# A change to a kernel

A Trainium2 kernel in raw Bass. Each change is traced through the code before it is run; then its result is given, and at the end why.

## The inputs

From the reference program:

~~~python
kernel_name = 'mk_decoder_preln_d2_seqx_r8_1dfb91'
~~~

The reference program's inputs, by name, type and shape:

~~~text
x: float32 [8, 128, 128]
ctx_1024: float32 [8, 128, 128]
mask_Bx1xSxS2_ik1: int32 [8, 1, 128, 128]
L0_attn_W_in: float32 [128, 128]
L0_attn_W_val: float32 [128, 128]
L0_attn_W_q: float32 [128, 128]
L0_attn_W_mix: float32 [4, 128]
L0_attn_W_rout: float32 [128, 128]
L0_attn_W_up: float32 [128, 128]
L0_attn_W_gate: float32 [128, 128]
L0_attn_W_down: float32 [128, 128]
L0_attn_logit_decay: float32 [4, 32]
L0_attn_initial_state: float32 [4, 32]
L0_xattn_Wq: float32 [128, 128]
L0_xattn_bq: float32 [128]
L0_xattn_Wk: float32 [128, 128]
L0_xattn_bk: float32 [128]
L0_xattn_Wv: float32 [128, 128]
L0_xattn_bv: float32 [128]
L0_xattn_Wo: float32 [128, 128]
L0_xattn_bo: float32 [128]
L0_ffn_router_w: float32 [16, 128]
L0_ffn_bias: float32 [16]
L0_ffn_gate_w: float32 [16, 128, 128]
L0_ffn_up_w: float32 [16, 128, 128]
L0_ffn_down_w: float32 [16, 128, 128]
L0_ffn_sh_gate_w: float32 [128, 256]
L0_ffn_sh_up_w: float32 [128, 256]
L0_ffn_sh_down_w: float32 [256, 128]
L1_attn_lt_w_in: float32 [384, 128]
L1_attn_lt_b_in: float32 [384]
L1_attn_lt_w_out: float32 [128, 128]
L1_attn_lt_b_out: float32 [128]
L1_attn_st_w_in: float32 [384, 128]
L1_attn_st_b_in: float32 [384]
L1_attn_st_w_out: float32 [128, 128]
L1_attn_st_b_out: float32 [128]
L1_attn_protos: float32 [8, 128]
L1_attn_fus_w: float32 [128, 256]
L1_attn_fus_b: float32 [128]
L1_ffn_centroids: float32 [8, 128]
L1_ffn_W1: float32 [8, 128, 512]
L1_ffn_b1: float32 [8, 512]
L1_ffn_W2: float32 [8, 512, 128]
L1_ffn_b2: float32 [8, 128]
~~~

## The kernel

This version passes the check below. Parts that the changes do not touch are left out, as marked.

~~~python
from contextlib import ExitStack
import concourse.bass as bass
from concourse import mybir
F32 = mybir.dt.float32
F16 = mybir.dt.float16
BF16 = mybir.dt.bfloat16
I32 = mybir.dt.int32
ALU = mybir.AluOpType
ACT = mybir.ActivationFunctionType
X = mybir.AxisListType.X
B, S, D = 8, 128, 128
H, HD = 16, 8
G, J = 4, 4
SLOT = 32
SPLIT_ROWS = 24
BITS = 6
MAX_SCALE = 256.0
BIG = float(2 ** 100)
# ... lines 19 to 25 left out
SEGS = 8
# ... lines 27 to 30 left out
        self.kind, self.i, self.n, self.norm = kind, i, n, norm
def one(ap):
    return ap.rearrange("p a n -> p (a n)")
def program(nc, A, out):
    ctx = ExitStack()
    with ctx:
        def sb(name, shape, dt=F32):
            return ctx.enter_context(nc.sbuf_tensor(name, shape, dt))
# ... lines 39 to 43 left out
        xn = sb("xn", [128, B, D])
        xnT_all = sb("xnT_all", [128, B * S])
        xnT = sb("xnT", [128, 2 * S])
# ... lines 47 to 52 left out
        ident_h = sb("ident_h", [128, 128], F16)
# ... lines 54 to 60 left out
        wb = sb("wb", [128, 6 * D])
        wd = sb("wd", [128, 10 * D + SEGS])
# ... lines 63 to 77 left out
        mix_rep = sb("mix_rep", [128, B, D])
        ctxT = sb("ctxT", [128, 2, 2, S])
        ctx_tok = sb("ctx_tok", [128, 2, 2, D])
        mask_in = sb("mask_in", [128, 2, 2, S], I32)
# ... lines 82 to 89 stand in the diff
        ones_pad = sb("ones_pad", [128, 160])
        qkT = sb("qkT", [128, 2, 8, S], F16)
        qmT = sb("qmT", [128, 2, G, S], F16)
# ... lines 93 to 98 stand in the diff
        longT = sb("longT", [128, 2, S])
        short = sb("short", [128, 2, D])
        shortT = sb("shortT", [128, 2, S])
        lone = sb("lone", [128, 2, 2])
        lone_x = sb("lone_x", [128, 2, D])
        seg_m = sb("seg_m", [128, 2, 4])
        seg_c = sb("seg_c", [128, 2, SEGS])
        onehot = sb("onehot", [128, 2, SEGS], F16)
        seg_cnt = sb("seg_cnt", [128, 2, SEGS])
        seg_code = sb("seg_code", [128, 2, 2 * BITS, SEGS])
        seg_bits = sb("seg_bits", [128, 2, 2 * BITS])
        masked = sb("masked", [128, 2, S])
        mask_any = sb("mask_any", [128, 2, 2])
        mask_b = sb("mask_b", [128, 2, 2, S], BF16)
        rstd_any = sb("rstd_any", [128, B])
        sg = sb("sg", [128, B, E0])
        sg_b = sb("sg_b", [128, B, E0])
        pairs = sb("pairs", [128, B * 4, 6])
        grp = sb("grp", [128, B, 4])
# ... lines 118 to 146 left out
        sc = [pb("sc0", 1024), pb("sc1", 1024)]
        bk4, bk5, bk6, bk7 = (pb(f"bk{n}", 512) for n in (4, 5, 6, 7))
        bk7h = bk7[:, :].bitcast(F16)
# ... lines 150 to 154 left out
        own = lambda a: a.rearrange("p (i c) -> p i c", c=40)[:, :, 0:HD]
        ld_x, ld_wa, ld_wb, ld_const = (sem(n) for n in ("ld_x", "ld_wa", "ld_wb", "ld_const"))
        ld_ctx_t, ld_ctx, ld_mask = ([sem(f"{n}_{k}") for k in "ab"] for n in ("ld_ctx_t", "ld_ctx", "ld_mask"))
# ... lines 158 to 162 left out
        ln_stats, ln_step, xn_done, xnT_ps, xnT_sb, x_done, x_end = (
            sem(n) for n in ("ln_stats", "ln_step", "xn_done", "xnT_ps", "xnT_sb", "x_done", "x_end"))
        (a_mix_ps, a_mix, a_mixT, a_sub, a_exp, a_proj, a_sig, a_silu, a_upd, a_scan, a_upg, a_qs, a_rs, a_read,
         a_out) = (
            sem("a_" + n) for n in ("mix_ps", "mix", "mixT", "sub", "exp", "proj", "sig", "silu", "upd", "scan",
                                    "upg", "qs", "rs", "read", "out"))
        qk_ps, v_ps, rope_m, rope_rd, qkv_sb, v_sb = (
            sem(n) for n in ("qk_ps", "v_ps", "rope_m", "rope_rd", "qkv_sb", "v_sb"))
        u_hi, u_lo, u_stack_ps, u_qkT, u_s, u_max, u_mhi, u_m, u_qm_ps, u_qmT = (
            sem("u_" + n) for n in ("hi", "lo", "stack_ps", "qkT", "s", "max", "mhi", "m", "qm_ps", "qmT"))
# ... lines 173 to 182 stand in the diff
        c_whi, c_wlo, c_gu, c_silu, c_act, c_ghi, c_glo, c_y, c_acc = (
            sem("c_" + n) for n in ("whi", "wlo", "gu", "silu", "act", "ghi", "glo", "y", "acc"))
        f_whi, f_wlo, f_h, f_gelu, f_hi_d, f_hi_a, f_lo, f_y, f_acc = (
            sem("f_" + n) for n in ("whi", "wlo", "h", "gelu", "hi_d", "hi_a", "lo", "y", "acc"))
        XN_B, XN_C, XN_D, XN_F = 8, 16, 24, 40
# ... lines 188 to 192 left out
        UNITS_D = 8
        KIND = {"cross": 0, "long": 0, "segment": 1, "given": 2}
        OUT_B = 4
        OUT_D = 6
        def cross(i):
            return Pair("cross", i, 2 * i, i)
        def long(j):
            return Pair("long", j, UNITS_D + 4 * j, j)
        def segment(j):
            return Pair("segment", j, UNITS_D + 2 + 4 * j, None)
        def given(j):
            return Pair("given", j, UNITS_D + 2 * B + 2 * j, B // 2 + j)
        def slot_of(p):
            return (4 if p.kind == "given" else 0) + 2 * (p.i % 2)
        def place(n):
# ... lines 208 to 215 stand in the diff
            return qkv[:, s, 0:D], qkv[:, s, D:2 * D], qkv[:, s, 2 * D:]
        def attention_b(stage):
# ... lines 218 to 222 left out
        def attention_de(stage):
# ... lines 224 to 226 left out
            at = lambda t: order[t] if 0 <= t < count else None
# ... lines 228 to 233 left out
        B_QK, B_V, B_O = 0, 512, 640
# ... lines 235 to 239 left out
        def _(sp):
# ... lines 241 to 246 left out
            sp.dma_start(wb[:, :], A["wb"]).then_inc(ld_wb, 16)
# ... lines 248 to 288 left out
        def _(pool):
# ... lines 290 to 304 left out
            pool.memset(k_stack[:, :, :], 0.0).then_inc(ready, 1)
# ... lines 306 to 325 left out
            heads = lambda a: a.rearrange("p (h c) -> p h c", c=HD)
            def copy_values(p, s):
                n = p.n + s
                _, _, v = parts(p, s)
                if p.kind == "cross":
                    pool.wait_ge(v_sb, n + 1)
                elif p.kind == "given":
                    pool.wait_ge(ld_ctx[p.i % 2], 16 * (p.i // 2) + 16)
                else:
                    pool.wait_ge(qkv_sb, n + 1 - UNITS_D)
                if n >= 2:
                    pool.wait_ge(u_av, n - 1)
# ... lines 338 to 348 stand in the diff
            def finish_norm(nxt):
                at = slot_of(nxt)
                rsqrt((LN_B if nxt.kind == "cross" else LN_D) + nxt.norm, 2, at=at)
                if nxt.kind == "given":
                    pool.wait_ge(e_any, 3 * nxt.i + 3)
                    pool.tensor_tensor(rstd_any[:, at:at + 2], rstd[:, at:at + 2], mask_any[:, :, 1], ALU.mult)\
                        .then_inc(e_q, 1)
            def stage(r, p, q, nxt=None, late=None, ahead=None, last=None):
# ... lines 357 to 367 stand in the diff
                    weights1_low(0, 0)
                    weights1_low(1, 1)
# ... lines 370 to 376 stand in the diff
                pool.wait_ge(c_ghi, n + 1)
                pool.tensor_tensor(gated_lo[:, k % DEPTH, :], gated[:, k % DEPTH, :], gated_hi[:, k % DEPTH, :],
# ... lines 379 to 402 left out
        def _(act):
            def evac_xT(dst, src, count):
                act.wait_ge(xnT_ps, count)
                act.activation(dst, src, ACT.Copy).then_inc(xnT_sb, 1)
# ... lines 407 to 427 left out
            def weights_high(e, count, slot):
# ... lines 429 to 432 left out
                act.activation(w0_hi[:, slot, :], w0[:, slot, :], ACT.Copy).then_inc(c_whi, 1)
            def weights1_high(e, count, slot):
# ... lines 435 to 437 left out
                act.activation(w1_hi[:, slot, :], w1[:, slot, 0:1024], ACT.Copy).then_inc(f_whi, 1)
            for e in range(DEPTH):
                weights_high(e, 1, e)
            def exp(n, half):
                act.wait_ge(u_st, 2 * n + 2 - half)
                act.activation(probs[:, n % 2, half, :], sc[half][:, :], ACT.Exp, scale=HD ** -0.5).then_inc(u_exp, 1)
            def values_in(r, s):
# ... lines 445 to 451 stand in the diff
                act.activation(qkv[:, s, :], bk5[:, 0:384], ACT.Copy).then_inc(qkv_sb, 1)
            def stacks(n, s):
                act.wait_ge(u_stack_ps, n + 1)
                act.activation(qkT[:, s, :, :].rearrange("p a b -> p (a b)"), bk7h, ACT.Copy).then_inc(u_qkT, 1)
            def stacks_m(n, s):
                act.wait_ge(u_qm_ps, n + 1)
# ... lines 458 to 465 stand in the diff
                if r and r.kind == "cross":
                    values_in(r, 0)
                if late:
                    act.wait_ge(d_shT_ps, late.i + 1)
                    act.activation(shortT[:, :, :].rearrange("p s t -> p (s t)"), bk4[:, 0:256], ACT.Copy)\
# ... lines 471 to 494 stand in the diff
                    weights1_high(0, 1, 0)
                    weights1_high(1, 1, 1)
# ... lines 497 to 503 left out
            def gated_high(n, k):
                act.wait_ge(c_act, n + 1)
                act.activation(gated_hi[:, k % DEPTH, :], gated[:, k % DEPTH, :], ACT.Copy).then_inc(c_ghi, 1)
# ... lines 507 to 558 left out
        def _(pe):
# ... lines 560 to 564 left out
            def add_bias(dst, at, width):
                pe.matmul(dst, ones_h[:, :], bias[:, at:at + width], start=True, stop=True)
# ... lines 567 to 608 left out
            def stack_T(p, s):
                n = p.n + s
                pe.wait_ge(u_lo, n + 1)
                if n >= 2:
# ... lines 613 to 623 stand in the diff
                wide = dst.rearrange("p (g q) -> p g q", g=G)
                if swap:
                    pe.matmul(wide, mask, ident_b[:, :].unsqueeze(1).to_broadcast([128, G, S]), start=True, stop=True)
                else:
                    pe.matmul(wide, ident_b[:, :], mask.unsqueeze(1).to_broadcast([128, G, S]), start=True, stop=True)
            def heads(p, s, half, rows, stationary, moving, swap):
                mask = p.kind == "given"
                if mask:
                    for jj in range(2):
                        mask_pass(sc[half][:, jj * 512:(jj + 1) * 512], mask_b[:, p.i % 2, s, :], swap)
                for g in range(G):
                    for jj in range(2):
                        r = slice(32 * (2 * half + jj), 32 * (2 * half + jj) + rows)
                        mm = pe.matmul(sc[half][:, jj * 512 + g * 128:jj * 512 + (g + 1) * 128],
                                       stationary(r, g), moving(r, g), start=not mask, stop=True,
                                       skip_group_check=mask)
                return mm
            def scores(p, s, half):
                n = p.n + s
                rows = SPLIT_ROWS + BITS if p.kind == "segment" else SPLIT_ROWS
# ... lines 644 to 649 stand in the diff
                    pe.wait_ge(u_exp, 2 * n - 1)
                heads(p, s, half, rows, lambda r, g: qkT[r, s, g, :], lambda r, g: qkT[r, s, 4 + g, :],
                      False).then_inc(u_s, 1)
            def scores_T(q, s, half, more):
                n = q.n + s
                pe.wait_ge(u_qmT, n + 1)
                if half == 0 and more:
                    pe.wait_ge(u_max, 2 * n + 3)
# ... lines 658 to 669 stand in the diff
                for i in (2 * half + 1, 2 * half):
                    for g in range(G):
                        c = slice((i % 2 * G + g) * 128, (i % 2 * G + g + 1) * 128)
# ... lines 673 to 687 stand in the diff
                if half == 0:
                    mm.then_inc(u_av, 1)
            def normed(r):
                if r.kind == "cross":
                    if r.i:
                        pe.wait_ge(rope_rd, r.n)
                    transposes(bk5[:, 0:256], XN_B + r.n, 2, at=slot_of(r))
                else:
                    if r.i:
                        pe.wait_ge(qkv_sb, 4 * r.i)
                    transposes(bk5[:, 0:256], XN_D + 2 * r.norm, 2, at=slot_of(r))
            def inputs(r, s, q):
                if r.kind == "cross":
                    pe.wait_ge(ld_ctx_t[r.i % 2], 16 * (r.i // 2) + 16)
                    pe.wait_ge(xnT_sb, XT_B + r.i + 1)
                    if s == 1:
                        pe.wait_ge(rope_rd, r.n + 1)
                    context = ctxT[:, r.i % 2, s, :]
                    add_bias(bk5[:, :], B_QK, 512)
                    out_q = bk5[:, :].rearrange("p (a b c) -> p a b c", a=2, b=2)
                    for k, lhs in enumerate((xnT[:, s * S:(s + 1) * S], context)):
                        mm = pe.matmul(out_q[:, :, k, :], lhs,
# ... lines 710 to 722 stand in the diff
                    if s == 1 or r.kind == "segment":
                        pe.wait_ge(qkv_sb, r.n + s - UNITS_D)
# ... lines 725 to 747 stand in the diff
                        pe.wait_ge(x_end, q.i)
                    for s in range(2):
                        mm = pe.transpose(bk4[:, 256 + 128 * s:384 + 128 * s], aoT[:, 2, s, :], ident[:, :])
                    mm.then_inc(given_ps, 1)
                if q.kind == "cross":
                    pe.wait_ge(x_done, 2 + q.i)
                    for s in range(2):
                        dst = bk4[:, 256 + 128 * s:384 + 128 * s]
                        add_bias(dst, B_O, 128)
                        mm = pe.matmul(dst, aoT[:, 0, s, :], wb[:, 5 * D:], start=False, stop=True,
                                       skip_group_check=True)
                    mm.then_inc(o_ps, 1)
            def late_projections(late, r):
# ... lines 761 to 767 stand in the diff
                    dst = bk4[:, 256 + 128 * s:384 + 128 * s]
                    add_bias(dst, B_STO, 128)
                    mm = pe.matmul(dst, aoT[:, 1, s, :], wd[:, 7 * D:8 * D], start=False, stop=True,
                                   skip_group_check=True)
                mm.then_inc(d_short_ps, 1)
            def late_transposes(late):
                pe.wait_ge(d_short, late.i + 1)
                pe.wait_ge(d_long, late.i + 1)
                for s in range(2):
                    mm = pe.transpose(bk4[:, 128 * s:128 * s + 128], short[:, s, :], ident[:, :])
                mm.then_inc(d_shT_ps, 1)
            def late_fusion(late):
                pe.wait_ge(d_shT, late.i + 1)
                for s in range(2):
                    dst = bk4[:, 256 + 128 * s:384 + 128 * s]
                    add_bias(dst, B_FUS, 128)
                    pe.matmul(dst, longT[:, s, :], wd[:, 8 * D:9 * D], start=False, stop=False,
                              skip_group_check=True)
                    mm = pe.matmul(dst, shortT[:, s, :], wd[:, 9 * D:10 * D], start=False, stop=True,
# ... lines 787 to 840 stand in the diff
            pe.wait_ge(made, 4)
# ... lines 842 to 911 left out
            def mixed(n, k, first):
# ... lines 913 to 917 left out
                for b in range(HALF):
                    t = slice(b * 128, (b + 1) * 128)
                    dst = (bk4, bk5)[h][:, t]
                    for fc in range(FC1):
                        c = slice(512 + fc * 128, 512 + (fc + 1) * 128)
                        pe.matmul(dst, hid_hi[:, h, fc, t], w1_hi[:, slot, c], start=b == 0 and fc == 0, stop=False,
                                  skip_group_check=True)
                        pe.matmul(dst, hid_hi[:, h, fc, t], w1_lo[:, slot, c], start=False, stop=False,
                                  skip_group_check=True)
# ... lines 927 to 969 left out
        def _(dve):
# ... lines 971 to 1024 left out
            for h in range(2):
                t = slice(h * 512, (h + 1) * 512)
                dve.wait_ge(a_silu, h + 1)
                dve.tensor_tensor(cand[:, t], cand[:, t], wg[:, t], ALU.mult).then_inc(a_upd, 1)
            for h in range(2):
# ... lines 1030 to 1037 left out
                dve.tensor_tensor(wg[:, t], (bank_a, bank_b)[h], states[:, t], ALU.mult).then_inc(a_qs, 1)
                dve.wait_ge(a_proj, 9 + h)
                dve.wait_ge(a_silu, 3 + h)
                dve.tensor_tensor(local_gate[:, t], (bank_c, bank_d)[h], local_gate[:, t], ALU.mult).then_inc(a_upg, 1)
                dve.wait_ge(a_mixT, 1)
                dve.wait_ge(a_rs, h + 1)
                dve.tensor_tensor(states[:, t], (bk6, bk7)[h][:, :], wg[:, t], ALU.mult).then_inc(a_read, 1)
            for h in range(2):
                xs = x_all[:, HALF * h:HALF * (h + 1), :].rearrange("p b d -> p (b d)")
                dve.wait_ge(a_out, h + 1)
                dve.tensor_tensor(xs, (bk4, bk5)[h][:, :], xs, ALU.add).then_inc(x_done, 1)
                if h == 0:
# ... lines 1050 to 1072 stand in the diff
                dve.wait_ge(u_mhi, n + 1)
                dve.scalar_tensor_tensor(slots[:, :, :, top + 1], m, -1.0 / MAX_SCALE, slots[:, :, :, top],
                                         ALU.mult, ALU.subtract).then_inc(u_m, 1)
            def normalise(q, s):
# ... lines 1077 to 1084 left out
                dve.tensor_tensor(aoT[:, KIND[q.kind], s, :], AV, inv_sum[:, s, :], ALU.mult).then_inc(u_norm, 1)
            def rotate(p, s):
# ... lines 1087 to 1097 stand in the diff
                each = lambda a: a.unsqueeze(2).to_broadcast([128, 2, SEGS])
# ... lines 1099 to 1111 stand in the diff
                code = small[:, 24:].rearrange("p (c e) -> p c e", e=SEGS)
                for s in range(2):
# ... lines 1114 to 1146 stand in the diff
                if i:
                    dve.wait_ge(e_mask, i)
                dve.tensor_scalar(masked[:, :, :], mask_in[:, i % 2, :, :], 0, None, ALU.is_equal).then_inc(e_any, 1)
                dve.wait_ge(e_any, 3 * i + 1)
# ... lines 1151 to 1163 stand in the diff
                    dve.wait_ge(o_ps, q.i + 1)
                    dve.tensor_tensor(both(q.i), at, both(q.i), ALU.add).then_inc(x_done, 1)
                elif q.kind == "given":
                    dve.wait_ge(given_ps, q.i + 1)
                    dve.tensor_tensor(both(q.i), at, both(q.i), ALU.add).then_inc(x_end, 1)
                elif q.kind == "segment":
                    dve.wait_ge(o_ps, OUT_B + q.i + 1)
# ... lines 1171 to 1176 stand in the diff
                op.then_inc(d_short, 1)
            def low_part(ffn, h):
                t = slice(h * 512, (h + 1) * 512)
                dve.wait_ge(x_hi, X_HI[ffn] + h + 1)
# ... lines 1181 to 1200 stand in the diff
                    dve.wait_ge(x_done, OUT_D + nxt.i + 1)
                norm_stats(2 * nxt.i, 2, (LN_B if nxt.kind == "cross" else LN_D) + nxt.norm, at=slot_of(nxt))
            def stage(r, p, q, nxt=None, late=None, ahead=None, last=None):
                if p:
# ... lines 1205 to 1219 stand in the diff
                    if ahead == LN_C:
                        dve.wait_ge(x_done, 4)
# ... lines 1222 to 1227 left out
                    maxima(p, 1, 0)
                if late:
# ... lines 1230 to 1235 stand in the diff
                    norm_apply(0, 4, ahead, at=4)
                if nxt and late:
                    start_norm(nxt)
                if nxt:
                    at, scale = slot_of(nxt), rstd
                    if nxt.kind == "given":
# ... lines 1242 to 1257 stand in the diff
                    if last == LN_C:
                        dve.wait_ge(x_done, 5)
# ... lines 1260 to 1267 left out
            dve.wait_ge(x_done, 2 + B // 2)
# ... lines 1269 to 1276 left out
            def top(k, values, rest, width):
# ... lines 1278 to 1310 left out
            def route_groups():
                other = grp[:, :, :].unsqueeze(2).to_broadcast([128, B, 4, 4])
                own = grp[:, :, :].unsqueeze(3).to_broadcast([128, B, 4, 4])
# ... lines 1314 to 1467 left out
~~~

## The check

Each version is built for the chip and then run in the instruction-level simulator with its race detector on. The run must end, and the outputs must be finite and agree with the reference within bounds. A version can fail by a data race, a semaphore race, a deadlock, NaN or inf, wrong values, a read of memory that it has not written, or a refusal by the build. The simulator fills memory that was never written with NaN and refuses most reads of bytes that still belong to an earlier tile.

## Change 1, to the kernel above

~~~diff
--- before.py
+++ after.py
@@ -82,8 +82,6 @@
         qkv = sb("qkv", [128, 2, 3 * D])
         rope_c = sb("rope_c", [128, 2, 2 * D])
         rope_s = sb("rope_s", [128, 2, 2 * D])
-        q_stack = sb("q_stack", [128, 2, H * SLOT], F16)
-        k_stack = sb("k_stack", [128, 2, H * SLOT], F16)
         q_seg = sb("q_seg", [128, 2, H * SLOT], F16)
         k_seg = sb("k_seg", [128, 2, H * SLOT], F16)
         v_pad = sb("v_pad", [128, 2, G, 160])
@@ -93,6 +91,7 @@
         smax = sb("smax", [128, 2, H])
         probs = sb("probs", [128, 2, 2, 1024])
         p_hi = sb("p_hi", [128, 2, 2, 1024], F16)
+        q_stack, k_stack = (p_hi[:, k, :, :].rearrange("p h (n c) -> p (h n) c", c=H * SLOT) for k in range(2))
         p_lo = sb("p_lo", [128, 2, 2, 1024], F16)
         inv_sum = sb("inv_sum", [128, 2, S])
         aoT = sb("aoT", [128, 3, 2, S])
@@ -173,10 +172,10 @@
         u_st, u_exp, u_vpad, u_av, u_rsum, u_norm = (
             sem("u_" + n) for n in ("st", "exp", "vpad", "av", "rsum", "norm"))
         o_ps, given_ps = (sem(n) for n in ("o_ps", "given_ps"))
-        (d_seg_ps, d_onehot, d_bits_m, d_bits, d_cnt_ps, d_long, d_short_ps, d_lx, d_short, d_shT_ps,
+        (d_seg_ps, d_onehot, d_bits_m, d_bits, d_cnt_ps, d_long, d_short_ps, d_lx, d_alone, d_short, d_shT_ps,
          d_shT, e_mask, e_q, e_any) = (
             sem(n) for n in ("d_seg_ps", "d_onehot", "d_bits_m", "d_bits", "d_cnt_ps", "d_long",
-                             "d_short_ps", "d_lx", "d_short", "d_shT_ps", "d_shT", "e_mask", "e_q", "e_any"))
+                             "d_short_ps", "d_lx", "d_alone", "d_short", "d_shT_ps", "d_shT", "e_mask", "e_q", "e_any"))
         r_ps, r_low, r_exp, r_gates, gT_ps, gT_sb, b2_ps, chained = (
             sem(n) for n in ("r_ps", "r_low", "r_exp", "r_gates", "gT_ps", "gT_sb", "b2_ps", "chained"))
         x_hi, x_lo = sem("x_hi"), sem("x_lo")
@@ -208,8 +207,11 @@
             return (n % 2, n // 2) if n < 4 else (n // 2, n % 2)
         def last_of_half(n):
             return max((m for m in range(n) if place(m)[1] == place(n)[1]), default=None)
-        def stacks_of(p):
-            return (q_seg, k_seg, SPLIT_ROWS + BITS) if p.kind == "segment" else (q_stack, k_stack, SPLIT_ROWS)
+        def stacks_of(p, s):
+            if p.kind == "segment":
+                return q_seg[:, s, :], k_seg[:, s, :], SPLIT_ROWS + BITS
+            at = 2 * (p.i % 2) + s
+            return q_stack[:, at, :], k_stack[:, at, :], SPLIT_ROWS
         def parts(p, s):
             if p.kind == "given":
                 return xn[:, slot_of(p) + s, :], ctx_tok[:, p.i % 2, s, :], ctx_tok[:, p.i % 2, s, :]
@@ -338,11 +340,59 @@
                 pool.sem_inc(wait_held_p, 1)
                 pool.tensor_copy(v_pad[:, s, :, :].rearrange("p g (i c) -> p g i c", c=40)[:, :, :, 0:HD],
                                  v.rearrange("p (g i c) -> p g i c", g=G, c=HD)).then_inc(u_vpad, 1)
+            def split_high(p, s):
+                n = p.n + s
+                q, k, _ = parts(p, s)
+                q_all, k_all, _ = stacks_of(p, s)
+                qs = q_all.rearrange("p (h a c) -> p h a c", a=4, c=HD)
+                ks = k_all.rearrange("p (h a c) -> p h a c", a=4, c=HD)
+                twice = lambda a: heads(a).unsqueeze(2).to_broadcast([128, H, 2, HD])
+                if p.kind == "cross":
+                    pool.wait_ge(rope_rd, n + 1)
+                    pool.tensor_tensor(qkv[:, s, 0:2 * D], rope_c[:, s, :], rope_s[:, s, :], ALU.add).then_inc(rope_m, 1)
+                    pool.wait_ge(rope_m, n + 1)
+                elif p.kind == "given":
+                    pool.wait_ge(ld_ctx[p.i % 2], 16 * (p.i // 2) + 16)
+                    pool.wait_ge(xn_done, XN_D + 2 * p.norm + s + 1)
+                else:
+                    pool.wait_ge(qkv_sb, n + 1 - UNITS_D)
+                if n >= 4:
+                    pool.wait_ge(u_qm_ps, n - 3)
+                pool.tensor_copy(qs[:, :, 0:2, :], twice(q))
+                pool.tensor_copy(ks[:, :, 0:3:2, :], twice(k)).then_inc(u_hi, 1)
+            def segment_rows(p):
+                pool.wait_ge(d_bits_m, p.i + 1)
+                if p.i:
+                    pool.wait_ge(u_qm_ps, p.n - 2)
+                for k, stack in enumerate((q_seg, k_seg)):
+                    for s in range(2):
+                        row = stack[:, s, :].rearrange("p (h c) -> p h c", c=SLOT)[:, :, SPLIT_ROWS:SPLIT_ROWS + BITS]
+                        op = pool.tensor_copy(row, seg_bits[:, s:s + 1, k * BITS:(k + 1) * BITS]
+                                             .to_broadcast([128, H, BITS]))
+                op.then_inc(d_bits, 1)
+            def alone(p):
+                i = p.i
+                pool.wait_ge(d_lx, 7 * i + 7)
+                if i:
+                    pool.wait_ge(d_short, i)
+                pool.tensor_scalar(lone[:, :, 0], seg_m[:, :, 2], 1.0, None, ALU.is_equal)
+                pool.tensor_scalar(lone[:, :, 1], seg_m[:, :, 2], 1.0, None, ALU.is_gt).then_inc(d_alone, 1)
+                pool.wait_ge(d_alone, 2 * i + 1)
+                for s in range(2):
+                    op = pool.tensor_scalar(lone_x[:, s, :], xn[:, slot_of(p) + s, :], lone[:, s, 0:1], None, ALU.mult)
+                op.then_inc(d_alone, 1)
+            def inputs_given(p):
+                i = p.i
+                pool.wait_ge(e_any, 3 * i + 3)
+                for s in range(2):
+                    op = pool.tensor_scalar(mask_b[:, i % 2, s, :], masked[:, s, :], mask_any[:, s, 1:2], -BIG, ALU.mult,
+                                            ALU.mult)
+                op.then_inc(e_mask, 1)
             def split_low(r, s):
-                q_all, k_all, _ = stacks_of(r)
+                q_all, k_all, _ = stacks_of(r, s)
                 qq, kk, _ = parts(r, s)
-                qs = q_all[:, s, :].rearrange("p (h c) -> p h c", c=SLOT)
-                ks = k_all[:, s, :].rearrange("p (h c) -> p h c", c=SLOT)
+                qs = q_all.rearrange("p (h c) -> p h c", c=SLOT)
+                ks = k_all.rearrange("p (h c) -> p h c", c=SLOT)
                 pool.wait_ge(u_hi, r.n + s + 1)
                 pool.tensor_tensor(qs[:, :, 16:24], heads(qq), qs[:, :, 0:8], ALU.subtract)
                 pool.tensor_tensor(ks[:, :, 8:16], heads(kk), ks[:, :, 0:8], ALU.subtract).then_inc(u_lo, 1)
@@ -357,11 +407,16 @@
                 if p:
                     copy_values(p, 0)
                 if r:
+                    if r.kind == "segment":
+                        segment_rows(r)
+                    split_high(r, 0)
                     split_low(r, 0)
                 if nxt and not late:
                     finish_norm(nxt)
                 if p:
                     copy_values(p, 1)
+                if r and r.kind == "given":
+                    inputs_given(r)
                 if ahead:
                     rsqrt(ahead, 4, at=4)
                 if ahead == LN_F:
@@ -370,7 +425,10 @@
                 if nxt and late:
                     finish_norm(nxt)
                 if r:
+                    split_high(r, 1)
                     split_low(r, 1)
+                if r and r.kind == "segment":
+                    alone(r)
             rsqrt(LN_B, 2)
             attention_b(stage)
             def gated_low(n, k):
@@ -445,7 +503,7 @@
                 if r.n >= 2:
                     act.wait_ge(u_vpad, r.n - 1 + s)
                 act.wait_ge(v_ps, r.n + s + 1)
-                act.activation(qkv[:, s, 2 * D:], bk6[:, 384:512], ACT.Copy).then_inc(v_sb, 1)
+                act.activation(qkv[:, s, 2 * D:], bk4[:, 0:128], ACT.Copy).then_inc(v_sb, 1)
             def inputs(r, s):
                 act.wait_ge(u_vpad, r.n - 1 + s)
                 act.wait_ge(qk_ps, r.n + s + 1)
@@ -458,8 +516,13 @@
                 act.activation(qmT[:, s, :, :].rearrange("p a b -> p (a b)"), bk7h[:, 0:512], ACT.Copy)\
                    .then_inc(u_qmT, 1)
             def stage(r, p, q, nxt=None, late=None, ahead=None, last=None):
+                own = r and r.kind in ("long", "segment")
                 if r and r.kind in ("cross", "long"):
                     evac_xT(xnT[:, :], bk5[:, 0:256], (XT_B if r.kind == "cross" else XT_D) + r.i + 1)
+                if q:
+                    stacks_m(q.n + 1, 1)
+                if own:
+                    inputs(r, 0)
                 if q:
                     exp(q.n + 1, 1)
                     exp(q.n + 1, 0)
@@ -471,24 +534,20 @@
                        .then_inc(d_shT, 1)
                 if p:
                     stacks(p.n + 1, 1)
-                if r and r.kind in ("long", "segment"):
-                    inputs(r, 0)
-                if p:
                     stacks_m(p.n, 0)
+                if own:
+                    inputs(r, 1)
+                if p:
                     exp(p.n, 1)
                     exp(p.n, 0)
+                if r and r.kind == "cross":
+                    values_in(r, 1)
                 if r:
-                    if r.kind == "cross":
-                        values_in(r, 1)
                     stacks(r.n, 0)
-                    if r.kind in ("long", "segment"):
-                        inputs(r, 1)
                 if q and q.kind == "segment":
                     act.wait_ge(d_short_ps, q.i + 1)
                     act.activation(longT[:, :, :].rearrange("p s t -> p (s t)"), bk4[:, 0:256], ACT.Identity,
                                    bias=lt_bo[:, 0:1]).then_inc(d_long, 1)
-                if p:
-                    stacks_m(p.n + 1, 1)
                 if ahead:
                     evac_parts(ahead, 0)
                 if ahead == LN_F:
@@ -613,11 +672,11 @@
                     pe.wait_ge(u_qmT, n - 1)
                 if s == 0 and p.kind == "segment":
                     pe.wait_ge(d_bits, p.i + 1)
-                q_all, k_all, _ = stacks_of(p)
+                q_all, k_all, _ = stacks_of(p, s)
                 for g in range(G):
-                    pe.transpose(bk7h[:, g * 128:(g + 1) * 128], q_all[:, s, g * 128:(g + 1) * 128], ident_h[:, :])
+                    pe.transpose(bk7h[:, g * 128:(g + 1) * 128], q_all[:, g * 128:(g + 1) * 128], ident_h[:, :])
                 for g in range(G):
-                    mm = pe.transpose(bk7h[:, 512 + g * 128:640 + g * 128], k_all[:, s, g * 128:(g + 1) * 128],
+                    mm = pe.transpose(bk7h[:, 512 + g * 128:640 + g * 128], k_all[:, g * 128:(g + 1) * 128],
                                       ident_h[:, :])
                 mm.then_inc(u_stack_ps, 1)
             def mask_pass(dst, mask, swap):
@@ -644,6 +703,8 @@
                 pe.wait_ge(u_qkT, n + 1)
                 if p.kind == "given":
                     pe.wait_ge(e_mask, p.i + 1)
+                if half == 0 and n >= 1:
+                    pe.wait_ge(u_max, 2 * n - 1)
                 if half == 0 and n >= 2:
                     pe.wait_ge(u_exp, 2 * n - 2)
                 if half == 1 and n >= 1:
@@ -658,12 +719,12 @@
                 heads(q, s, half, SLOT, lambda r, g: qkT[r, s, 4 + g, :], lambda r, g: qmT[r, s, g, :],
                       True).then_inc(u_st, 1)
             def stack_maxima(p, s, following):
-                n, q_all = p.n + s, stacks_of(p)[0]
+                n, q_all = p.n + s, stacks_of(p, s)[0]
                 pe.wait_ge(u_m, n + 1)
                 if following:
                     pe.wait_ge(u_qkT, n + 2)
                 for g in range(G):
-                    mm = pe.transpose(bk7h[:, g * 128:(g + 1) * 128], q_all[:, s, g * 128:(g + 1) * 128],
+                    mm = pe.transpose(bk7h[:, g * 128:(g + 1) * 128], q_all[:, g * 128:(g + 1) * 128],
                                       ident_h[:, :])
                 mm.then_inc(u_qm_ps, 1)
             def products(s, half, dst, table):
@@ -673,15 +734,13 @@
                         mm = pe.matmul(dst[32 * g:32 * g + 32, :], table(g, 32 * i), probs[:, s, half, c],
                                        start=dst is AV and i == J - 1, stop=i == 0, skip_group_check=True)
                 return mm
-            def values(n, s, half, r):
+            def values(n, s, half):
                 own_v = lambda g, at: v_pad[:, s, g, at:at + 32]
                 own_one = lambda g, at: ones_pad[:, at:at + 32]
                 if half == 1:
                     pe.wait_ge(u_vpad, n + 1)
                     if n >= 1:
                         pe.wait_ge(u_norm, n)
-                    if r and r.kind == "cross":
-                        pe.wait_ge(v_sb, r.n + 2 - s)
                 pe.wait_ge(u_exp, 2 * n + 2 - half)
                 products(s, half, AV, own_v)
                 mm = products(s, half, SUMS, own_one)
@@ -710,13 +769,6 @@
                                        wb[:, 2 * k * D:2 * (k + 1) * D].rearrange("p (a c) -> p a c", a=2),
                                        start=False, stop=True, skip_group_check=True)
                     mm.then_inc(qk_ps, 1)
-                    if s == 1:
-                        pe.wait_ge(v_sb, r.n + 1)
-                    if q:
-                        pe.wait_ge(u_norm, q.n + 1 + s)
-                    add_bias(bk6[:, 384:512], B_V, 128)
-                    pe.matmul(bk6[:, 384:512], context, wb[:, 4 * D:5 * D], start=False, stop=True,
-                              skip_group_check=True).then_inc(v_ps, 1)
                 elif r.kind in ("long", "segment"):
                     at, bias = (0, B_LT) if r.kind == "long" else (3, B_ST)
                     pe.wait_ge(xnT_sb, XT_D + r.i + 1)
@@ -725,23 +777,33 @@
                     add_bias(bk5[:, 0:384], bias, 384)
                     pe.matmul(bk5[:, 0:384], xnT[:, s * S:(s + 1) * S], wd[:, at * D:(at + 3) * D],
                               start=False, stop=True, skip_group_check=True).then_inc(qk_ps, 1)
-                    if s == 1 and r.kind == "long":
-                        if r.i >= 1:
-                            pe.wait_ge(d_lx, 9 * r.i - 3)
-                        if r.i >= 2:
-                            pe.wait_ge(x_done, OUT_D + r.i - 1)
-                        for k in range(2):
-                            mm = pe.matmul(bk4[:, 384 + 8 * k:392 + 8 * k], xnT[:, k * S:(k + 1) * S], wd[:, 10 * D:],
-                                           start=True, stop=True)
-                        mm.then_inc(d_seg_ps, 1)
+            def values_of(r, s, q):
+                if s == 1:
+                    pe.wait_ge(v_sb, r.n + 1)
+                elif q:
+                    pe.wait_ge(x_done, 2 + q.i)
+                add_bias(bk4[:, 0:128], B_V, 128)
+                pe.matmul(bk4[:, 0:128], ctxT[:, r.i % 2, s, :], wb[:, 4 * D:5 * D], start=False, stop=True,
+                          skip_group_check=True).then_inc(v_ps, 1)
+            def logits_of_segments(r):
+                if r.i >= 1:
+                    pe.wait_ge(d_lx, 7 * r.i - 1)
+                if r.i >= 2:
+                    pe.wait_ge(x_done, OUT_D + r.i - 1)
+                for k in range(2):
+                    mm = pe.matmul(bk4[:, 384 + 8 * k:392 + 8 * k], xnT[:, k * S:(k + 1) * S], wd[:, 10 * D:],
+                                   start=True, stop=True)
+                mm.then_inc(d_seg_ps, 1)
             def segments(r):
                 pe.wait_ge(d_onehot, r.i + 1)
                 for s in range(2):
                     mm = pe.matmul(bk4[:, 400 + 8 * s:408 + 8 * s], ones_f[:, :], onehot[:, s, :],
                                    start=True, stop=True)
                 mm.then_inc(d_cnt_ps, 1)
-            def outputs(q):
+            def outputs(q, r):
                 pe.wait_ge(u_norm, q.n + 2)
+                if r and r.kind == "cross":
+                    pe.wait_ge(v_sb, r.n + 2)
                 if q.kind == "given":
                     pe.wait_ge(x_done, OUT_D + B // 2)
                     if q.i:
@@ -761,7 +823,7 @@
                 pe.wait_ge(u_norm, late.n + 2)
                 pe.wait_ge(x_done, OUT_D + late.i)
                 if r.kind == "segment":
-                    pe.wait_ge(d_lx, 9 * r.i + 6)
+                    pe.wait_ge(d_lx, 7 * r.i + 6)
                 pe.matmul(bk4[:, 0:256], wd[:, 6 * D:7 * D], aoT[:, 0, :, :].rearrange("p s t -> p (s t)"),
                           start=True, stop=True)
                 for s in range(2):
@@ -787,54 +849,62 @@
                                    skip_group_check=True)
                 mm.then_inc(o_ps, 1)
             def stage(r, p, q, nxt=None, late=None, ahead=None, last=None):
+                plain = not r or r.kind == "given"
+                if q and plain:
+                    stack_maxima(q, 1, p)
                 if p:
                     scores(p, 0, 0)
                 if r and r.kind in ("cross", "long"):
                     normed(r)
+                if q and not plain:
+                    stack_maxima(q, 1, p)
+                if not plain:
+                    inputs(r, 0, q)
                 if q:
                     scores_T(q, 1, 1, p)
+                    scores_T(q, 1, 0, p)
                 if p:
                     stack_T(p, 1)
                 if late:
                     late_transposes(late)
-                if r and r.kind != "cross":
-                    inputs(r, 0, q)
-                if q:
-                    scores_T(q, 1, 0, p)
                 if p:
                     scores(p, 0, 1)
                 if r and r.kind == "cross":
-                    inputs(r, 0, q)
+                    values_of(r, 0, q)
                 if r and r.kind == "segment":
                     segments(r)
                 if q:
-                    values(q.n + 1, 1, 1, r)
-                    values(q.n + 1, 1, 0, r)
-                if p:
-                    stack_maxima(p, 0, True)
+                    values(q.n + 1, 1, 1)
+                    values(q.n + 1, 1, 0)
                 if late:
                     late_fusion(late)
+                if p and plain:
+                    stack_maxima(p, 0, True)
                 if p:
                     scores(p, 1, 0)
+                if p and not plain:
+                    stack_maxima(p, 0, True)
+                if not plain:
+                    inputs(r, 1, q)
+                if p:
                     scores_T(p, 0, 1, True)
+                    scores_T(p, 0, 0, True)
                 if r:
                     stack_T(r, 0)
-                    if r.kind != "cross":
-                        inputs(r, 1, q)
-                if p:
-                    scores_T(p, 0, 0, True)
+                if p:
                     scores(p, 1, 1)
                 if r and r.kind == "cross":
-                    inputs(r, 1, q)
-                if p:
-                    values(p.n, 0, 1, r)
+                    values_of(r, 1, q)
+                if r and r.kind == "long":
+                    logits_of_segments(r)
+                if p:
+                    values(p.n, 0, 1)
                 if q and q.kind == "segment":
                     late_projections(q, r)
                 elif q and q.kind != "long":
-                    outputs(q)
-                if p:
-                    values(p.n, 0, 0, r)
-                    stack_maxima(p, 1, r)
+                    outputs(q, r)
+                if p:
+                    values(p.n, 0, 0)
                 if ahead:
                     transposes(bk5[:, :], XN_OF[ahead], 4, at=4)
             pe.wait_ge(ready, 4)
@@ -1050,23 +1120,14 @@
                     dve.wait_ge(x_done, 1)
                     norm_stats(0, 2, LN_B)
             dve.wait_ge(x_done, 2)
-            heads_of = lambda a: a.rearrange("p (h c) -> p h c", c=HD)
-            def split_high(p, s):
-                q, k, _ = parts(p, s)
-                q_all, k_all, _ = stacks_of(p)
-                qs = q_all[:, s, :].rearrange("p (h a c) -> p h a c", a=4, c=HD)
-                ks = k_all[:, s, :].rearrange("p (h a c) -> p h a c", a=4, c=HD)
-                twice = lambda a: heads_of(a).unsqueeze(2).to_broadcast([128, H, 2, HD])
-                dve.tensor_copy(qs[:, :, 0:2, :], twice(q))
-                dve.tensor_copy(ks[:, :, 0:3:2, :], twice(k)).then_inc(u_hi, 1)
             def maxima(p, s, half):
-                n, (q_all, _, top) = p.n + s, stacks_of(p)
+                n, (q_all, _, top) = p.n + s, stacks_of(p, s)
                 dve.wait_ge(u_s, 2 * n + half + 1)
                 dve.tensor_reduce(smax[:, s, 8 * half:8 * half + 8],
                                   sc[half][:, :].rearrange("p (h k) -> p h k", k=S), X, ALU.max).then_inc(u_max, 1)
                 if half == 0:
                     return
-                slots = q_all[:, s, :].rearrange("p (g j c) -> p g j c", g=G, c=SLOT)
+                slots = q_all.rearrange("p (g j c) -> p g j c", g=G, c=SLOT)
                 m = smax[:, s, :].rearrange("p (j g) -> p g j", j=J)
                 dve.wait_ge(u_max, 2 * n + 2)
                 dve.tensor_scalar(slots[:, :, :, top], m, -1.0 / MAX_SCALE, None, ALU.mult).then_inc(u_mhi, 1)
@@ -1087,11 +1148,9 @@
                 n = p.n + s
                 dve.wait_ge(qk_ps, n + 1)
                 if n >= 2:
-                    dve.wait_ge(u_lo, n - 1)
+                    dve.wait_ge(rope_m, n - 1)
                 dve.tensor_tensor(rope_c[:, s, :], bk5[:, 0:256], rope[:, 0:256], ALU.mult)
                 dve.tensor_tensor(rope_s[:, s, :], bk5[:, 256:512], rope[:, 256:512], ALU.mult).then_inc(rope_rd, 1)
-                dve.wait_ge(rope_rd, n + 1)
-                dve.tensor_tensor(qkv[:, s, 0:2 * D], rope_c[:, s, :], rope_s[:, s, :], ALU.add).then_inc(rope_m, 1)
             def inputs_segment(p):
                 i = p.i
                 logits = bk4[:, 384:400].rearrange("p (s e) -> p s e", s=2)
@@ -1099,13 +1158,13 @@
                 falling = small[:, 0:SEGS].unsqueeze(1).to_broadcast([128, 2, SEGS])
                 dve.wait_ge(d_seg_ps, i + 1)
                 dve.tensor_reduce(seg_m[:, :, 0], logits, X, ALU.max).then_inc(d_lx, 1)
-                dve.wait_ge(d_lx, 9 * i + 1)
+                dve.wait_ge(d_lx, 7 * i + 1)
                 dve.tensor_tensor(seg_c[:, :, :], logits, each(seg_m[:, :, 0]), ALU.is_equal).then_inc(d_lx, 1)
-                dve.wait_ge(d_lx, 9 * i + 2)
+                dve.wait_ge(d_lx, 7 * i + 2)
                 dve.tensor_tensor(seg_c[:, :, :], seg_c[:, :, :], falling, ALU.mult).then_inc(d_lx, 1)
-                dve.wait_ge(d_lx, 9 * i + 3)
+                dve.wait_ge(d_lx, 7 * i + 3)
                 dve.tensor_reduce(seg_m[:, :, 1], seg_c[:, :, :], X, ALU.max).then_inc(d_lx, 1)
-                dve.wait_ge(d_lx, 9 * i + 4)
+                dve.wait_ge(d_lx, 7 * i + 4)
                 dve.tensor_tensor(onehot[:, :, :], seg_c[:, :, :], each(seg_m[:, :, 1]), ALU.is_equal)\
                    .then_inc(d_onehot, 1)
                 dve.wait_ge(d_onehot, i + 1)
@@ -1114,33 +1173,18 @@
                     op = dve.tensor_tensor(seg_code[:, s, :, :], code,
                                            onehot[:, s:s + 1, :].to_broadcast([128, 2 * BITS, SEGS]), ALU.mult)
                 op.then_inc(d_lx, 1)
-                dve.wait_ge(d_lx, 9 * i + 5)
+                dve.wait_ge(d_lx, 7 * i + 5)
                 dve.tensor_reduce(seg_bits[:, :, :].rearrange("p s c -> p (s c)"),
                                   seg_code[:, :, :, :].rearrange("p s c e -> p (s c) e"), X, ALU.add).then_inc(d_bits_m, 1)
-            def segment_rows(p):
-                dve.wait_ge(d_bits_m, p.i + 1)
-                for k, stack in enumerate((q_seg, k_seg)):
-                    for s in range(2):
-                        row = stack[:, s, :].rearrange("p (h c) -> p h c", c=SLOT)[:, :, SPLIT_ROWS:SPLIT_ROWS + BITS]
-                        op = dve.tensor_copy(row, seg_bits[:, s:s + 1, k * BITS:(k + 1) * BITS]
-                                             .to_broadcast([128, H, BITS]))
-                op.then_inc(d_bits, 1)
             def counts(p):
                 i = p.i
                 in_each = bk4[:, 400:416].rearrange("p (s e) -> p s e", s=2)
                 dve.wait_ge(d_cnt_ps, i + 1)
+                if i:
+                    dve.wait_ge(d_alone, 2 * i - 1)
                 dve.tensor_tensor(seg_cnt[:, :, :], in_each, onehot[:, :, :], ALU.mult).then_inc(d_lx, 1)
-                dve.wait_ge(d_lx, 9 * i + 6)
+                dve.wait_ge(d_lx, 7 * i + 6)
                 dve.tensor_reduce(seg_m[:, :, 2], seg_cnt[:, :, :], X, ALU.add).then_inc(d_lx, 1)
-            def alone(p):
-                i = p.i
-                dve.wait_ge(d_lx, 9 * i + 7)
-                dve.tensor_scalar(lone[:, :, 0], seg_m[:, :, 2], 1.0, None, ALU.is_equal)
-                dve.tensor_scalar(lone[:, :, 1], seg_m[:, :, 2], 1.0, None, ALU.not_equal).then_inc(d_lx, 1)
-                dve.wait_ge(d_lx, 9 * i + 8)
-                for s in range(2):
-                    op = dve.tensor_scalar(lone_x[:, s, :], xn[:, slot_of(p) + s, :], lone[:, s, 0:1], None, ALU.mult)
-                op.then_inc(d_lx, 1)
             def masks_given(p):
                 i = p.i
                 dve.wait_ge(ld_mask[i % 2], 16 * (i // 2) + 16)
@@ -1151,13 +1195,6 @@
                 dve.tensor_reduce(mask_any[:, :, 0], masked[:, :, :], X, ALU.min).then_inc(e_any, 1)
                 dve.wait_ge(e_any, 3 * i + 2)
                 dve.tensor_scalar(mask_any[:, :, 1], mask_any[:, :, 0], 0.0, None, ALU.is_equal).then_inc(e_any, 1)
-            def inputs_given(p):
-                i = p.i
-                dve.wait_ge(e_any, 3 * i + 3)
-                for s in range(2):
-                    op = dve.tensor_scalar(mask_b[:, i % 2, s, :], masked[:, s, :], mask_any[:, s, 1:2], -BIG, ALU.mult,
-                                           ALU.mult)
-                op.then_inc(e_mask, 1)
             def outputs(q):
                 at = bk4[:, 256:512].rearrange("p (s d) -> p s d", s=2)
                 if q.kind == "cross":
@@ -1171,6 +1208,7 @@
                     dve.tensor_tensor(both(q.i), at, both(q.i), ALU.add).then_inc(x_done, 1)
             def short_rows(q):
                 dve.wait_ge(d_long, q.i + 1)
+                dve.wait_ge(d_alone, 2 * q.i + 2)
                 for s in range(2):
                     op = dve.scalar_tensor_tensor(short[:, s, :], bk4[:, 256 + 128 * s:384 + 128 * s],
                                                   lone[:, s, 1:2], lone_x[:, s, :], ALU.mult, ALU.add)
@@ -1181,20 +1219,6 @@
                 dve.tensor_tensor(xT_lo[:, t], xnT_all[:, t], xT_hi[:, t], ALU.subtract).then_inc(x_lo, 1)
             def both(i):
                 return x_all[:, 2 * i:2 * i + 2, :]
-            def inputs_high(r, s):
-                n = r.n + s
-                if r.kind == "cross":
-                    rotate(r, s)
-                    dve.wait_ge(rope_m, n + 1)
-                elif r.kind == "given":
-                    dve.wait_ge(ld_ctx[r.i % 2], 16 * (r.i // 2) + 16)
-                    dve.wait_ge(xn_done, XN_D + 2 * r.norm + s + 1)
-                else:
-                    dve.wait_ge(qkv_sb, n + 1 - UNITS_D)
-                if n >= 2:
-                    back = 2 if r.kind == "cross" or r.kind == "given" and r.i or n < UNITS_D + 2 else 4
-                    dve.wait_ge(u_qm_ps, n - back + 1)
-                split_high(r, s)
             def start_norm(nxt):
                 if nxt.kind == "given":
                     masks_given(nxt)
@@ -1205,15 +1229,12 @@
                     maxima(p, 0, 0)
                 if q:
                     normalise(q, 0)
+                if r and r.kind == "cross":
+                    rotate(r, 0)
                 if p:
                     maxima(p, 0, 1)
-                if r:
-                    inputs_high(r, 0)
                 if r and r.kind == "segment":
-                    segment_rows(r)
                     counts(r)
-                if r and r.kind == "given":
-                    inputs_given(r)
                 if nxt and not late:
                     start_norm(nxt)
                 if ahead:
@@ -1230,6 +1251,8 @@
                     outputs(late)
                 if q:
                     normalise(q, 1)
+                if r and r.kind == "cross":
+                    rotate(r, 1)
                 if p:
                     maxima(p, 1, 1)
                 if ahead:
@@ -1242,16 +1265,10 @@
                         dve.wait_ge(e_q, nxt.i + 1)
                         scale = rstd_any
                     norm_apply(2 * nxt.i, 2, (LN_B if nxt.kind == "cross" else LN_D) + nxt.norm, at=at, scale=scale)
-                if r:
-                    inputs_high(r, 1)
                 if r and r.kind == "long":
                     inputs_segment(segment(r.i))
                 if q and q.kind == "segment":
                     short_rows(q)
-                if r and r.kind == "segment":
-                    if q:
-                        dve.wait_ge(d_short, q.i + 1)
-                    alone(r)
                 if q and q.kind in ("cross", "given"):
                     outputs(q)
                 if last:
~~~

### Trace

1. The diff, hunk by hunk:
 - `q_stack`/`k_stack` stop being own tensors and become views of `p_hi`, [128, 4, 512] F16 each.
 - A semaphore `d_alone` is added.
 - `stacks_of(p, s)` picks slot `2 * (p.i % 2) + s`; the segment kind keeps `q_seg`/`k_seg`.
 - Pool gains `split_high`, `segment_rows`, `alone` and `inputs_given`, and calls them in its `stage`.
 - ACT: `values_in` reads bk4[:, 0:128] instead of bk6[:, 384:512]; `inputs` moves earlier, and the s=1 `stacks_m` moves from the end of a stage to near the start of the next.
 - PE: `scores` gains a `u_max` wait, `values_of` and `logits_of_segments` are split out, and `stage` is reordered.
 - DVE: `split_high`, `segment_rows`, `alone`, `inputs_given` and `inputs_high` leave; `rotate` is called directly; the `d_lx` period goes from 9 to 7; `short_rows` waits on `d_alone`.

2. Views. `p_hi[:, k, :, :]` is [128, 2, 1024]; "p h (n c) -> p (h n) c" with c=512 gives 4 slots of 512. `k_stack[:, :, :]` is still memset as a whole by the printed `pool.memset`. The fill of `q_stack`, and any other line that names `p_hi`, lie in lines left out.

3. Is a stack slot rewritten before its last reader is done? `split_high` has `if n >= 4: pool.wait_ge(u_qm_ps, n - 3)`, that is, unit n-4 transposed.
 - Cross n=4 uses slot 0, last held by unit 0: exact.
 - Long 0, n=8, slot 0: last holder is unit 4, exact.
 - Long 1, n=12, slot 2: last holder unit 6, covered by unit 8.
 - Segment n=14: last holder unit 10, exact.
 - Given 0, n=24, slot 0: last holder long 2 at n=16, covered.
 - Given 2, n=28: last holder unit 24, exact.
The slots are ordered.

4. `rotate` waits `rope_m >= n - 1`, so Pool's add of unit n-2 has read the same `rope_c[:, s]`. Pool's add waits `rope_rd >= n + 1`, and the copy after it waits `rope_m >= n + 1`. All three operands are in SBUF, so Pool may use them.

5. `d_lx` per segment: five increments in `inputs_segment` (1 to 4, then the code product as 5), then two in `counts` (6, 7). The waits 7i+1 to 7i+7 fit. `logits_of_segments` waits 7i-1 = 7(i-1)+6, after the count read. `d_alone` rises by two per segment; `counts` waits 2i-1, which the first increment of `alone(i-1)` supplies, and `short_rows` waits 2i+2 for segment i. These close.

6. `sc` banks. sc0 goes S(u), T(u-1), S(u+1). T(u-1) waits `u_max >= 2u + 1`; S(u+1) waits `u_exp >= 2u`, which is exp of (u-1, half 0). sc1: S(u) waits `u_exp >= 2u - 1`, half 1 of unit u-1. The added `u_max` wait in `scores` is for the earlier unit's maxima and asks for nothing later in the stream.

7. bk7h: `stack_maxima(q, 1, p)` waits `u_qkT` for p's first unit, evacuated the stage before by `stacks(r.n, 0)`. `stack_T(p, 1)` waits `u_qmT >= p.n`, supplied by the moved `stacks_m(q.n + 1, 1)`. Ordered.

8. Stage progress for long/segment: ACT `inputs(r, 0)` waits `u_vpad >= r.n - 1`, which `copy_values(p, 0)`, first on Pool, supplies. ACT `inputs(r, 1)` needs `copy_values(p, 1)`, which needs `u_av` from `values(q.n + 1)`, whose `exp` precedes on ACT. No cycle here.

9. The given kind: does moving `inputs_given` to Pool keep its place relative to the mask work for the next pair? On DVE, `start_norm(nxt)` calls `masks_given(nxt)`, which has `if i: dve.wait_ge(e_mask, i)` before its first `e_any` increment. `e_mask` reaches i only when `inputs_given(given(i-1))` has run. On Pool the stage order is now `copy_values(p, 0)`, `split_high(r, 0)`, `split_low(r, 0)`, then `if nxt and not late: finish_norm(nxt)`, then `copy_values(p, 1)`, then `inputs_given(r)`. `finish_norm` for a given pair contains `pool.wait_ge(e_any, 3 * nxt.i + 3)`.

10. Which pair is `nxt`? The line that sets it is left out, but the old DVE stage ran `inputs_given(r)` just before `start_norm(nxt)` on one queue. Had `nxt` been two given pairs ahead, `e_mask >= i` would have needed an increment still behind it on that queue. Since xn for `nxt` must be ready when it becomes `r`, `nxt` is the pair after `r`. Unit numbers put given 0 to 3 at n=24, 26, 28, 30, contiguous.

11. Take r = given 1, nxt = given 2, no `late`.
 - `e_any` is 6 after given 0 and 1; `e_mask` is 1.
 - DVE in `masks_given(2)`: `wait_ge(e_mask, 2)`, blocked until Pool's `inputs_given(given 1)`.
 - Pool in `finish_norm(given 2)`: `wait_ge(e_any, 9)`, blocked until DVE's `masks_given(2)`.
 - `inputs_given(given 1)` stands later on Pool, behind that wait.
Each waits for the other. No other printed line increments `e_mask`.

12. Can `late` spare it? With `late`, `finish_norm(nxt)` runs in the later `if nxt and late` branch, after `inputs_given(r)`, and no cycle forms. `late` is a segment (it uses `d_short`, `shortT`), and segments alternate with longs, so `late` is set at most on every other stage. The transitions given 0→1, 1→2, 2→3 are three consecutive stages, so at least one has no `late`. If `late` trails `r` by three positions, the stages with r = given 0 and given 2 escape, and r = given 1 does not; under the other parity given 0 and given 2 are caught.

13. bk4[:, 0:128] for the values: `values_of(r, 1)` waits `v_sb`, `outputs` waits `v_sb >= r.n + 2`, and s=0 waits `x_done >= 2 + q.i`, which orders it after DVE's reads of bk4 for the pair before. No printed conflict among the three.

14. Weighing: the stack aliasing and semaphore counts hold as printed. The Pool/DVE cycle over `e_mask` and `e_any` depends on no timing and is certain on every schedule once the given pairs begin. The left-out `p_hi` users are a lesser uncertainty. The forecast is that the run stops in a deadlock in the given stages.

Verdict before the run: it deadlocks (chance of passing: 4 in 100).

### Result

The version deadlocked.

~~~text
DeadlockException: Deadlock detected!
simulate(): machine quiescent with 40 timeline(s) still parked — deadlock:
  core 0 I-127: parked on SemWait { wait: SyncWait { sync_type: semaphore, id: 160, ant_name: Some("u_vpad"), wait_mode: sem_ge_imm, wait_value: Some(26), wait_reg: None }, receive_overhead_ns: 0 }
  core 0 I-1317: parked on SemWait { wait: SyncWait { sync_type: semaphore, id: 158, ant_name: Some("u_st"), wait_mode: sem_ge_imm, wait_value: Some(50), wait_reg: None }, receive_overhead_ns: 8 }
[cut]
~~~

## Trying a fix

Step 11 found this fault. The wait for `u_st` 50 fits ACT's `exp(24, 0)`, with p = given 0 and r = given 1. `u_vpad` 26 is what `copy_values(p, 1)`, parked behind Pool's `finish_norm`, would supply; its waiter is likely a left-out load. The message is cut.

~~~diff
--- before.py
+++ after.py
@@ -412,10 +412,10 @@
                     split_high(r, 0)
                     split_low(r, 0)
-                if nxt and not late:
-                    finish_norm(nxt)
                 if p:
                     copy_values(p, 1)
                 if r and r.kind == "given":
                     inputs_given(r)
+                if nxt and not late:
+                    finish_norm(nxt)
                 if ahead:
                     rsqrt(ahead, 4, at=4)
~~~

Pool now raises `e_mask` before it waits for `e_any` 9, so DVE can run `masks_given`. Keeping `inputs_given` behind `copy_values(p, 1)` retains the `u_av` wait that orders the `mask_b` write after `scores_T(q, 1, 0, p)`. That `u_av` count needs only DVE work ahead of `start_norm`, so no new cycle appears. The left-out users of `p_hi` and the unexercised end of the run remain the risk; a pass is likely. Chance of passing: 82 in 100.

The patched version passed the check.

The run confirms that the reorder removes the deadlock and that no second fault shows in this check; the patched version was not run on a chip. The patch cures the cycle and keeps `mask_b` at two slots. It gives up an overlap: in a stage of any kind with p past cross 0 and without `late`, `finish_norm(nxt)` now also stands behind the `u_av` wait of `copy_values(p, 1)`. The waiter named for `u_vpad` was a guess at left-out lines.

## Why change 1 failed

The rule is that a queue must not wait for a count whose increments need a signal that stands later on that same queue. Before change 1, DVE ran `inputs_given(r)` ahead of `start_norm(nxt)`. The `mask_b` slots were protected there by `maxima(p, 0, 1)`, since PE issued `scores(p, 0, 1)` after `scores_T(q, 1, 0, p)`.

A chip would be harmed too: the code's waits cannot be met, and the Trainium skill's page on debugging hangs lists an unsatisfiable set of semaphore waits as a cause of hangs (not run).

The trace in hindsight. The forecast was right, and step 11 decided it. Step 10's choice of `nxt` and step 12's "If `late` trails `r` by three positions" rested on left-out lines; the run stopped in the stage that step 12 left as caught under that assumption. The doubt about other `p_hi` users in step 14 is settled for this check, since the patched version keeps the views and passes.

To carry over. When work that raises a semaphore moves to another engine's queue, check that its new place does not stand behind a wait whose increment itself depends on that semaphore. If the order is then changed, check which wait protects the buffer that the work writes, and keep the work behind it.
